# A change to a kernel

A Trainium2 kernel in raw Bass. Each change is traced through the code before it is run; then its result is given, and at the end why.

## The inputs

From the reference program:

~~~python
kernel_name = 'mk_gps_d1_gnn_r8_3a47c1'
~~~

The reference program's inputs, by name, type and shape:

~~~text
x: float32 [6250, 256]
src: int32 [200000]
dst: int32 [200000]
L0_gnn_W: float32 [256, 256]
L0_gnn_att_src: float32 [8, 32]
L0_gnn_att_dst: float32 [8, 32]
L0_gnn_bias: float32 [256]
L0_gnn_gamma: float32 [256]
L0_gnn_beta: float32 [256]
L0_mix_Wq: float32 [4, 256, 256]
L0_mix_Wk: float32 [4, 256, 256]
L0_mix_Wv: float32 [4, 256, 256]
L0_mix_Wo: float32 [4, 256, 256]
L0_mix_bo: float32 [4, 256]
L0_mix_ln1_g: float32 [4, 256]
L0_mix_ln1_b: float32 [4, 256]
L0_mix_W1: float32 [4, 256, 1024]
L0_mix_b1: float32 [4, 1024]
L0_mix_W2: float32 [4, 1024, 256]
L0_mix_b2: float32 [4, 256]
L0_mix_ln2_g: float32 [4, 256]
L0_mix_ln2_b: float32 [4, 256]
L0_ffn_gate_w: float32 [256, 8]
L0_ffn_gate_b: float32 [8]
L0_ffn_w1: float32 [8, 256, 1024]
L0_ffn_b1: float32 [8, 1024]
L0_ffn_w2: float32 [8, 1024, 256]
L0_ffn_b2: float32 [8, 256]
~~~

## The kernel

This version passes the check below. Parts that the changes do not touch are left out, as marked.

~~~python
import math
from contextlib import ExitStack
import concourse.bass as bass
from concourse import mybir
F32 = mybir.dt.float32
BF16 = mybir.dt.bfloat16
I32 = mybir.dt.int32
U32 = mybir.dt.uint32
U16 = mybir.dt.uint16
F32R = mybir.dt.float32r
ALU = mybir.AluOpType
ACT = mybir.ActivationFunctionType
AX = mybir.AxisListType
P = 125
D = 256
KC = D // 128
# ... lines 17 to 27 left out
        for i, sem in enumerate(self.sems):
# ... lines 29 to 36 left out
    def sb(self, name, shape, dt=F32):
        return self.ctx.enter_context(self.nc.sbuf_tensor(f"{self.stage}_{name}", shape, dt))
# ... lines 39 to 51 left out
    def sem(self, name):
        self.sems.append(self.nc.alloc_semaphore(f"{self.stage}_{name}"))
        return self.sems[-1]
# ... lines 55 to 57 left out
def seen(count):
    return count + 1
class Chain:
    def __init__(self, eng, sem):
        self.eng, self.sem, self.base, self.n = eng, sem, 0, 0
# ... lines 63 to 77 left out
    for _ in range(3):
# ... lines 79 to 97 left out
def split_high(dve, high, whole):
    return dve.tensor_copy(high.bitcast(F32R), whole)
def split_rest(dve, rest, whole, high):
    return dve.tensor_tensor(rest.bitcast(F32R), whole, high, ALU.subtract)
def product_of_parts(pe, out, lhs, rhs, start, stop):
    order = ((0, 0), (0, 1), (1, 0))
    for i, (a, b) in enumerate(order):
        last = pe.matmul(out, lhs[a].bitcast(F32R), rhs[b].bitcast(F32R), start=start and i == 0, stop=stop and i == len(order) - 1)
    return last
def row(vec, parts):
    return vec.rearrange("(a n) -> a n", a=1).broadcast_to([parts, vec.shape[0]])
def prepare(nc, io, dram, keep, NT):
    with ExitStack() as ctx:
# ... lines 111 to 125 left out
        x_loaded, w_loaded = k.sem("x_loaded"), k.sem("w_loaded")
# ... lines 127 to 143 left out
        def _(sp):
            sp.dma_start(x_all[:], io["x"].rearrange("(t p) d -> p t d", p=P)).then_inc(x_loaded, 16)
            sp.dma_start(w[:, :, 0:D], io["L0_gnn_W"].rearrange("(k p) d -> p k d", p=128)).then_inc(w_loaded, 16)
            for i, name in enumerate(("L0_gnn_att_src", "L0_gnn_att_dst")):
                sp.dma_start(att[:, i, :], row(io[name].rearrange("h d -> (h d)"), 128)).then_inc(w_loaded, 16)
# ... lines 149 to 172 left out
        def _(dve):
# ... lines 174 to 176 left out
            dve.wait_ge(w_loaded, seen(48))
# ... lines 178 to 234 left out
class Group:
    def __init__(self, i, j, k, layer, n_groups):
# ... lines 237 to 240 left out
        self.m_before = count(k - 1)
def pipeline(eng, layer, n_groups, steps):
    depth = max(lag for lag, _ in steps)
    def turn(k, j):
        for lag, f in steps:
            g = k - lag
            if isinstance(j, int) and not 0 <= g < n_groups:
                continue
            f(Group(g + 2 * j, j, g, layer, n_groups))
    pairs = (n_groups - depth) // 2
    for k in range(depth):
        turn(k, 0)
    with eng.Fori(0, pairs, 1) as j:
        turn(depth, j)
        turn(depth + 1, j)
    for k in range(depth + 2 * pairs, n_groups + depth):
        turn(k, 0)
def mix(nc, io, dram, keep, NT):
    N = io["x"].shape[0]
    L, _, FF = io["L0_mix_W1"].shape
    NG = NT // 2
    T2 = 2 * P
    FC = FF // 128
    SCALE = float(DH) ** -0.25
    uses = (NG // 2 + NG % 2, NG // 2)
    E_LOCAL = dram["src"].shape[1]
    with ExitStack() as ctx:
        k = Kit(nc, ctx, "mix")
        X = k.sb("X", [P, NT, D])
        at_w1 = 4 * (NT * D - 4 * KC * FF - 2 * FC * T2)
        (big, w1, w2, hL), (w1_high, w1_rest, w2_high, w2_rest, uT_high, uT_rest, hT_rest) = k.share(
            [("big", [128, NT, D]), ("w1", [128, KC, FF]), ("w2", [128, FC, D]), ("hL", [128, 2, KC, T2])],
            [("w1_high", [128, KC, FF]), ("w1_rest", [128, KC, FF]), ("w2_high", [128, FC, D]), ("w2_rest", [128, FC, D]),
             ("uT_high", [128, 2, FC, T2]), (None, at_w1), ("uT_rest", [128, 2, FC, T2]), (None, 4 * (4 * KC * FF // 2 - 2 * FC * T2)),
             ("hT_rest", [128, 2, KC, T2])])
# ... lines 276 to 280 left out
        b1 = k.sb("b1", [128, FC])
# ... lines 282 to 286 left out
        hT = k.sb("hT", [128, 2, KC, T2])
        kexp = k.sb("kexp", [128, 2, KC, T2])
# ... lines 289 to 298 left out
        wm = k.sb("wm", [128, KC, D])
# ... lines 300 to 304 left out
        hT_high = k.sb("hT_high", [128, 2, KC, T2])
        u_raw = kexp
# ... lines 307 to 309 left out
        def feat(bank):
            return bank[:, 0:KC * T2].rearrange("p (k n) -> p k n", k=KC)
        pair = lambda name: [k.sem(f"{name}{b}") for b in range(2)]
# ... lines 313 to 317 left out
        xhat_ready, xT_in_psum, hT_ready, h_stored = pair("xhat_ready"), pair("xT_in_psum"), pair("hT_ready"), pair("h_stored")
        k_in_psum, kmax_taken, k_copied = pair("k_in_psum"), pair("kmax_taken"), pair("k_copied")
        kbias_ready = k.sem("kbias_ready")
        h_loaded, kexp_ready, kx_in_psum, k_ready = pair("h_loaded"), pair("kexp_ready"), pair("kx_in_psum"), pair("k_ready")
        v_in_psum, v_ready, ctx_done = pair("v_in_psum"), pair("v_ready"), pair("ctx_done")
        ctx_ready, wm_in_psum, wm_ready = k.sem("ctx_ready"), k.sem("wm_in_psum"), k.sem("wm_ready")
        h_loaded2, q_in_psum, q_shifted, q_exped, q_ready = (pair(n) for n in ("h_loaded2_", "q_in_psum", "q_shifted", "q_exped", "q_ready"))
        qT_in_psum, qT_ready, attn_in_psum, attn_taken = pair("qT_in_psum"), pair("qT_ready"), pair("attn_in_psum"), pair("attn_taken")
        xhat2_ready, x1T_in_psum, h2T_ready = pair("xhat2_ready"), pair("x1T_in_psum"), pair("h2T_ready")
        up_in_psum, gelu_done = ([k.sem(f"{n}{f}") for f in range(FC // 2)] for n in ("up_in_psum", "gelu_done"))
        down_in_psum, down_taken = pair("down_in_psum"), pair("down_taken")
        bias_added = k.sem("bias_added")
        w_high_done, w_split = k.sem("w_high_done"), k.sem("w_split")
        h_high_done, h_split = pair("h_high_done"), pair("h_split")
        u_high_done, u_split = ([k.sem(f"{n}{f}") for f in range(FC // 2)] for n in ("u_high_done", "u_split"))
# ... lines 333 to 335 left out
        GB = 3
# ... lines 337 to 345 left out
        def _(sp):
            sp.dma_start(ie[:], dram["src"]).then_inc(src_loaded, 16)
            sp.dma_start(X[:], dram["res"][0].rearrange("(t p) d -> p t d", p=P)).then_inc(x_loaded, 16)
            with sp.Fori(0, L, 1) as l:
# ... lines 350 to 356 left out
                sp.dma_start(w1[:], io["L0_mix_W1"][ds(l, 1)].rearrange("l (k p) n -> p (l k) n", p=128)).then_inc(wb_loaded, 16)
                sp.dma_start(w2[:], io["L0_mix_W2"][ds(l, 1)].rearrange("l (k p) n -> p (l k) n", p=128)).then_inc(wb_loaded, 16)
                sp.dma_start(b2[:], io["L0_mix_b2"][ds(l, 1)][None].broadcast_to([P, 1, D])).then_inc(wb_loaded, 16)
                sp.dma_start(b1[:], io["L0_mix_b1"][ds(l, 1)].rearrange("l (k p) -> p (l k)", p=128),
# ... lines 361 to 365 left out
                for b in range(2):
                    wait_apart(sp, h_stored[b], seen((l + 1) * (16 * uses[b])), passed_sp)
                def load_h(g):
                    wait_apart(sp, v_in_psum[g.b], seen(g.m), passed_sp)
                    wait_apart(sp, q_in_psum[g.b], seen(l * uses[g.b]), passed_sp)
                    sp.dma_start(hL[:, g.b], dram["hT"][ds(g.i, 1)].rearrange("g p k n -> p (g k) n")).then_inc(h_loaded[g.b], 16)
                pipeline(sp, l, NG, [(0, load_h)])
                def load_h2(g):
                    wait_apart(sp, q_in_psum[g.b], seen(g.m), passed_sp)
                    wait_apart(sp, v_in_psum[g.b], seen((l + 1) * uses[g.b]), passed_sp)
# ... lines 376 to 378 left out
            for b in range(2):
                sp.wait_ge(kexp_ready[b], seen(L * uses[b]))
                sp.wait_ge(down_in_psum[b], seen(L * uses[b]))
# ... lines 382 to 386 left out
        def _(pool):
# ... lines 388 to 407 left out
            def store(r, b):
# ... lines 409 to 419 left out
            store(0, 0)
            gather(0, 2)
            store(0, 1)
            with pool.Fori(1, fills // GB, 1) as r:
                gather(r, 0)
                store(r - 1, 2)
                store_a(r - 1, GB)
                gather(r, 1)
                store(r, 0)
                gather(r, 2)
                store(r, 1)
            turns, rest = fills // GB, fills % GB
            if rest:
                gather(turns, 0)
            store(turns - 1, 2)
            store_a(turns - 1, GB)
            for b in range(rest):
                if b:
                    gather(turns, b)
                store(turns, b)
            if rest:
                store_a(turns, rest)
            for b in range(GB):
                pool.wait_ge(got_stored[b], (turns + (b < rest)) * 16)
            pool.wait_ge(got_a_stored, (turns + (rest > 0)) * 16)
# ... lines 445 to 448 left out
        def _(dve):
# ... lines 450 to 458 left out
            with dve.Fori(0, L, 1) as l:
# ... lines 460 to 471 left out
                def key_max(g):
                    dve.wait_ge(k_copied[g.b], seen(g.m + 1))
                    dve.tensor_reduce(kmaxs[:, :, ds(g.i, 1)], kT_all[:, :, ds(g.i * T2, T2)], AX.X, ALU.max).then_inc(kmax_taken[g.b], 1)
                for b in range(2):
                    dve.wait_ge(x1T_in_psum[b], seen(l * uses[b]))
                pipeline(dve, l, NG, [(0, norm(xhat_ready, xT_in_psum)), (2, key_max)])
                for b in range(2):
                    dve.wait_ge(kmax_taken[b], seen((l + 1) * uses[b]))
# ... lines 480 to 485 left out
                for b in range(2):
                    wait_apart(dve, q_exped[b], seen(l * uses[b]), passed_dve)
                pipeline(dve, l, NG, [(0, take_k)])
                for b in range(2):
                    dve.wait_ge(ctx_done[b], seen((l + 1) * uses[b]))
# ... lines 491 to 497 left out
                for kc in range(KC):
                    last = dve.tensor_scalar(wm[:, kc, :], ps[5][:, kc * D:(kc + 1) * D], krec[:, kc:kc + 1], None, ALU.mult)
# ... lines 500 to 518 left out
                def residual(banks, ready, taken, bias, sem):
                    def f(g):
# ... lines 521 to 526 left out
                        dve.tensor_tensor(rows, rows, bias[:].broadcast_to([P, 2, D]), ALU.add).then_inc(bias_added, 1)
# ... lines 528 to 535 left out
                for b in range(2):
                    dve.wait_ge(xT_in_psum[b], seen((l + 1) * uses[b]))
                dve.wait_ge(wb_loaded, seen((l + 1) * (16 * 4)))
                split_high(dve, w1_high[:], w1[:]).then_inc(w_high_done, 1)
                split_high(dve, w2_high[:], w2[:]).then_inc(w_high_done, 1)
                for i, (rest, whole, high) in enumerate(((w1_rest, w1, w1_high), (w2_rest, w2, w2_high))):
                    dve.wait_ge(w_high_done, seen(2 * l + i + 1))
                    split_rest(dve, rest[:], whole[:], high[:]).then_inc(w_split, 1)
                dve.wait_ge(w_split, seen(2 * l + 2))
                def split_h(g):
                    dve.wait_ge(h2T_ready[g.b], seen(g.m + 1))
                    split_high(dve, hT_high[:, g.b], hT[:, g.b]).then_inc(h_high_done[g.b], 1)
                    dve.wait_ge(h_high_done[g.b], seen(g.m + 1))
                    split_rest(dve, hT_rest[:, g.b], hT[:, g.b], hT_high[:, g.b]).then_inc(h_split[g.b], 1)
                def split_u(g):
                    n = dve.snap(l * NG + g.i)
                    def high(f):
                        dve.wait_ge(gelu_done[f], seen(n + 1))
                        split_high(dve, uT_high[:, g.b, 2 * f:2 * f + 2], u_raw[:, f % 2]).then_inc(u_high_done[f], 1)
                    def rest(f):
                        dve.wait_ge(u_high_done[f], seen(n + 1))
                        pair_f = slice(2 * f, 2 * f + 2)
                        split_rest(dve, uT_rest[:, g.b, pair_f], u_raw[:, f % 2], uT_high[:, g.b, pair_f]).then_inc(u_split[f], 1)
                    dve.wait_ge(down_in_psum[g.b], seen(g.m))
                    high(0)
                    for f in range(1, FC // 2):
                        high(f)
                        rest(f - 1)
                    rest(FC // 2 - 1)
                pipeline(dve, l, NG, [(0, norm(xhat2_ready, x1T_in_psum)), (1, split_h), (4, residual(6, down_in_psum, down_taken, b2, res2_done)), (2, split_u)])
# ... lines 566 to 569 left out
        def _(pe):
            ident = keep["ident"]
            pe.wait_ge(const_ready, seen(4))
            with pe.Fori(0, L, 1) as l:
                def all_of(sems, layers):
                    for b in range(2):
                        pe.wait_ge(sems[b], seen(layers * uses[b]))
# ... lines 577 to 581 left out
                def by_node(bank, lhs, w, first=True, last_half=True):
                    for t in range(2):
                        for kc in range(KC):
                            last = pe.matmul(tok(bank)[:, t, :], lhs[:, kc, t * P:(t + 1) * P], w[:, kc, :], start=(kc == 0), stop=(kc == KC - 1))
                    return last
                all_of(h2T_ready, l)
                for f in range(FC // 2):
# ... lines 589 to 617 left out
                def context(g):
                    pe.wait_ge(k_ready[g.b], seen(g.m + 1))
                    pe.wait_ge(v_ready[g.b], seen(g.m + 1))
                    for t in range(2):
                        for kc in range(KC):
                            half = slice(kc * 128, (kc + 1) * 128)
# ... lines 624 to 641 left out
                def attend(g):
# ... lines 643 to 645 left out
                    by_node(ps[6 + g.b], qT[:, g.b], wm).then_inc(attn_in_psum[g.b], 1)
# ... lines 647 to 655 left out
                def down(g):
                    pe.wait_ge(down_taken[g.b], seen(g.m))
                    n = pe.snap(l * NG + g.i)
                    for f in range(FC // 2):
                        pe.wait_ge(u_split[f], seen(n + 1))
                    for t in range(2):
                        for f in range(FC):
                            lhs = [u[:, g.b, f, t * P:(t + 1) * P] for u in (uT_high, uT_rest)]
                            last = product_of_parts(pe, tok(ps[6 + g.b])[:, t, :], lhs, (w2_high[:, f, :], w2_rest[:, f, :]), f == 0, f == FC - 1)
                    last.then_inc(down_in_psum[g.b], 1)
                def up(g):
                    pe.wait_ge(h_split[g.b], seen(g.m + 1))
                    n = pe.snap(l * NG + g.i)
                    for f in range(FC):
                        if f % 2 == 0:
                            pe.wait_ge(gelu_done[f // 2], seen(n))
                        for kc in range(KC):
                            lhs = [w[:, kc, f * 128:(f + 1) * 128] for w in (w1_high, w1_rest)]
                            last = product_of_parts(pe, feat(ps[2 + f // 2])[:, f % 2, :], lhs, (hT_high[:, g.b, kc, :], hT_rest[:, g.b, kc, :]),
                                                    kc == 0, kc == KC - 1)
                        if f % 2:
                            last.then_inc(up_in_psum[f // 2], 1)
                pe.wait_ge(w_split, seen((l + 1) * 2))
                pipeline(pe, l, NG, [(0, x1_transposes), (1, up), (2, down)])
        @block.scalar
        def _(act):
            with act.Fori(0, L, 1) as l:
                def all_of(sems, layers):
                    for b in range(2):
                        act.wait_ge(sems[b], seen(layers * uses[b]))
                act.wait_ge(wa_loaded, seen((l + 1) * (16 * 9)))
                for f in range(FC // 2):
                    act.wait_ge(up_in_psum[f], seen(l * NG))
                all_of(down_in_psum, l)
                def take_hT(which, in_psum, done, ready):
                    def f(g):
                        act.wait_ge(in_psum[g.b], seen(g.m + 1))
                        done(g)
                        for kc in range(KC):
                            last = act.activation(hT[:, g.b, kc, :], feat(ps[g.b])[:, kc, :], ACT.Identity,
                                                  bias=ln[:, which + 1, kc:kc + 1], scale=ln[:, which, kc:kc + 1])
                        last.then_inc(ready[g.b], 1)
                    return f
                def hT_stored(g):
                    act.wait_ge(k_in_psum[g.b], seen(g.m))
                    act.wait_ge(h_stored[g.b], seen(g.m * 16))
                def copy_k(g):
                    act.wait_ge(k_in_psum[g.b], seen(g.m + 1))
                    act.activation(kT_all[:, :, ds(g.i * T2, T2)], feat(ps[2 + g.b]), ACT.Copy).then_inc(k_copied[g.b], 1)
                pipeline(act, l, NG, [(0, take_hT(0, xT_in_psum, hT_stored, hT_ready)), (1, copy_k)])
                all_of(attn_in_psum, l)
                all_of(qT_in_psum, l)
                all_of(k_copied, l + 1)
                act.wait_ge(kbias_ready, seen(l + 1))
                def exp_k(g):
                    act.wait_ge(kx_in_psum[g.b], seen(g.m))
                    for kc in range(KC):
                        last = act.activation(kexp[:, g.b, kc, None, :], kT_all[:, kc:kc + 1, ds(g.i * T2, T2)], ACT.Exp, bias=kbias[:, kc:kc + 1], scale=SCALE,
                                              accum_out=ksums[:, kc, ds(g.i, 1)])
                    last.then_inc(kexp_ready[g.b], 1)
                def take_v(g):
                    act.wait_ge(v_in_psum[g.b], seen(g.m + 1))
                    act.wait_ge(ctx_done[g.b], seen(g.m))
                    act.activation(vt[:, g.b], tok(ps[2 + g.b]), ACT.Copy).then_inc(v_ready[g.b], 1)
                pipeline(act, l, NG, [(0, exp_k), (1, take_v)])
                all_of(ctx_done, l + 1)
                all_of(kx_in_psum, l + 1)
                def take_qT(g):
                    act.wait_ge(qT_in_psum[g.b], seen(g.m + 1))
                    act.wait_ge(attn_in_psum[g.b], seen(g.m))
                    act.activation(qT[:, g.b], feat(ps[2 + g.b]), ACT.Copy).then_inc(qT_ready[g.b], 1)
                def exp_q(g):
                    act.wait_ge(q_shifted[g.b], seen(g.m + 1))
                    act.wait_ge(qT_in_psum[g.b], seen(g.m))
                    act.activation(qe[:, g.b], qs[:, g.b], ACT.Exp, scale=SCALE).then_inc(q_exped[g.b], 1)
                pipeline(act, l, NG, [(2, take_qT), (0, exp_q)])
                all_of(k_in_psum, l + 1)
                for b in range(2):
                    act.wait_ge(h_stored[b], seen((l + 1) * (16 * uses[b])))
                act.wait_ge(wb_loaded, seen((l + 1) * (16 * 4)))
                all_of(down_in_psum, l)
                def h2T_used(g):
                    pass
                def gelu(g):
# ... lines 740 to 746 stand in the diff
                pipeline(act, l, NG, [(0, take_hT(2, x1T_in_psum, h2T_used, h2T_ready)), (1, gelu)])
def segments(nc, io, dram, keep, NT, plan_steps):
    N = io["x"].shape[0]
    E = io["src"].shape[0]
    EL = E // P
    CH = 500
    NC = E // CH
    SP_ = 110
    SC = plan_steps // SP_
    with ExitStack() as ctx:
        k = Kit(nc, ctx, "seg")
        AE = k.sb("AE", [P, EL, HEADS])
        dst = k.sb("dst", [P, EL], I32)
        pen = k.sb("pen", [P, EL])
        endT, carryT = k.sb("endT", [HEADS, P]), k.sb("carryT", [HEADS, P])
        firsts, lasts = k.sb("firsts", [HEADS, P], I32), k.sb("lasts", [HEADS, P], I32)
        joins, whole, pen8 = k.sb("joins", [HEADS, P]), k.sb("whole", [HEADS, P]), k.sb("pen8", [HEADS, P])
        start_row = k.sb("start_row", [1, NC], I32)
        starts = k.sb("starts", [P, NC], I32)
        junk = k.sb("junk", [P, CH])
        node = k.sb("node", [P, NT])
        count1, count2 = k.sb("count1", [P, NT]), k.sb("count2", [P, NT])
        chunk_f, chunk_i = k.sb("chunk_f", [P, NT]), k.sb("chunk_i", [P, NT], U32)
        rows = k.sb("rows", [P, NT, CH], I32)
        r0, r1 = k.sb("r0", [P, NT]), k.sb("r1", [P, NT])
        end_f = k.sb("end_f", [P, 1])
        last_f, last_i = k.sb("last_f", [P, NT]), k.sb("last_i", [P, NT], U32)
        part_f, part_i = k.sb("part_f", [P, NT]), k.sb("part_i", [P, NT], U32)
        bounds = k.sb("bounds", [P, P - 1])
        m_scan, m_carry = k.sb("m_scan", [P, NT, HEADS]), k.sb("m_carry", [P, NT, HEADS])
        spans, empty = k.sb("spans", [P, NT]), k.sb("empty", [P, NT])
        pair_v = k.sb("pair_v", [P, NT, 2 * HEADS])
        blk = k.sb("blk", [1, NT + 1])
        blk_i = k.sb("blk_i", [1, NT], I32)
        blk_row = k.sb("blk_row", [1, 3, NT])
        blk_all = k.sb("blk_all", [SP_, 3 * NT])
        step = k.sb("step", [SP_, SC])
        hit = k.sb("hit", [SP_, SC, NT])
        st_b, st_e, st_f = k.sb("st_b", [SP_, SC]), k.sb("st_e", [SP_, SC]), k.sb("st_f", [SP_, SC])
        plan = k.sb("plan", [SP_, 2, SC], I32)
        ones_row, zero_row = k.sb("ones_row", [1, NT]), k.sb("zero_row", [1, NT])
        n = {name: k.sem(name) for name in (
            "edges_loaded", "ends_loaded", "starts_loaded", "starts_spread", "iotas_ready", "done", "scanned", "scan_stored", "ends_ready",
            "carry_ready", "carry_stored", "chunks_ready", "rowptr_ready", "rowptr_stored", "rowptr_loaded",
            "last_ready", "blk_ready", "blk_spread", "plan_ready", "plan_stored", "plan_loaded")}
        for name in ("rows_gathered", "m_gathered"):
            n[name] = k.gather_sem(name)
        block = k.start()
        @block.sync
        def _(sp):
            sp.dma_start(start_row[:], io["dst"].rearrange("(a c e) -> a c e", a=1, e=CH)[:, :, 0],
                         allow_slow_non_contiguous=True).then_inc(n["starts_loaded"], 16)
            sp.dma_start(dst[:], io["dst"].rearrange("(p c) -> p c", p=P)).then_inc(n["edges_loaded"], 16)
            sp.dma_start(AE[:], dram["a_edge"].rearrange("p (c h) -> p c h", h=HEADS)).then_inc(n["edges_loaded"], 16)
            for tile, c in ((firsts, 0), (lasts, EL - 1)):
                sp.dma_start(tile[:], io["dst"].rearrange("(a p c) -> a p c", a=1, p=P)[:, :, c].broadcast_to([HEADS, P]),
                             allow_slow_non_contiguous=True).then_inc(n["ends_loaded"], 16)
            sp.wait_ge(n["rowptr_ready"], seen(1))
            sp.dma_start(dram["rowptr"][0:N].rearrange("(t p) -> p t", p=P), r0[:], allow_slow_non_contiguous=True).then_inc(n["rowptr_stored"], 16)
            sp.dma_start(dram["rowptr"][N:N + 1].rearrange("(a b) -> a b", a=1), end_f[0:1, :]).then_inc(n["rowptr_stored"], 16)
            sp.wait_ge(n["rowptr_stored"], seen(32))
            sp.dma_start(r1[:], dram["rowptr"][1:N + 1].rearrange("(t p) -> p t", p=P), allow_slow_non_contiguous=True).then_inc(n["rowptr_loaded"], 16)
            sp.dma_start(blk[:, 0:NT], dram["rowptr"][0:N].rearrange("(a t p) -> a t p", a=1, p=P)[:, :, 0],
# ... lines 810 to 932 left out
def aggregate(nc, io, dram, keep, NT, plan_steps):
    W = D + HEADS
    R = 4
    with ExitStack() as ctx:
# ... lines 937 to 964 left out
        def in_turns(eng, parts):
            depth = max(lag for lag, _, _ in parts)
            first = -(-depth // R) * R
            regs = [[eng.alloc_register(name=f"{k.stage}_{f.__name__}{b}") for b in range(R)] if field is not None else None for _, f, field in parts]
            def turns(i, j, n):
                for (lag, _, field), to in zip(parts, regs):
                    if field is not None:
                        q = lag % R
                        eng.load(to, plan[q:q + 1, field, ds(R * j + max(i - lag + q, 0), R)])
                for b in range(n):
                    for (lag, f, field), to in zip(parts, regs):
                        step = i + b - lag
# ... lines 977 to 983 left out
            for i in range(plan_steps, plan_steps + depth, R):
                turns(i, 0, min(R, plan_steps + depth - i))
# ... lines 986 to 1058 left out
        def _(act):
# ... lines 1060 to 1063 left out
            def exps(r, b):
                act.wait_ge(z_ready[b], seen(r + 1))
                act.activation(msg[:, b, :, D:W], msg[:, b, :, D:W], ACT.Relu, scale=-1.0).then_inc(z_below[b], 1)
# ... lines 1067 to 1074 left out
def combine_and_route(nc, io, dram, keep, NT, CAP, SLOTS):
    N = io["x"].shape[0]
    W = D + HEADS
    NX = io["L0_ffn_gate_w"].shape[1]
    BIG = float(1 << 20)
    PIECES = -(-NX * SLOTS * D // (128 * 2048))
    with ExitStack() as ctx:
# ... lines 1082 to 1090 left out
        gate_w, gate_b = k.sb("gate_w", [128, KC, NX]), k.sb("gate_b", [P, 1, NX])
# ... lines 1092 to 1094 left out
        logits, e, hot = k.sb("logits", [P, NT, NX]), k.sb("e", [P, NT, NX]), k.sb("hot", [P, NT, NX])
        expert_no = k.sb("expert_no", [P, 1, NX])
        total, upto = k.sb("total", [P, NT, NX]), k.sb("upto", [P, NT, NX])
        ones_row = k.sb("ones_row", [P, NT])
        col = {c: k.sb(f"col_{c}", [P, NT]) for c in ("top", "sum", "rec", "pick", "pos", "kept", "late", "slot")}
# ... lines 1100 to 1108 left out
        pair = lambda name: [k.sem(f"{name}{b}") for b in range(2)]
        h_copied, hT_in_psum, hT_ready, gate_done = pair("h_copied"), pair("hT_in_psum"), pair("hT_ready"), pair("gate_done")
        block = k.start()
        @block.sync
        def _(sp):
# ... lines 1114 to 1122 left out
            size = NX * SLOTS * D
# ... lines 1124 to 1135 left out
        def _(pool):
# ... lines 1137 to 1140 left out
            pool.iota(expert_no[:, 0, :], pattern=[[1, NX]], base=0, channel_multiplier=0, allow_small_or_imprecise_dtypes=True).then_inc(n["consts"], 1)
# ... lines 1142 to 1147 left out
            for t in range(NT):
                pool.indirect_dma_start(dram["buf"], bass.IndirectOffsetOnAxis(ap=slot_i[:, t:t + 1], axis=0), rows[:, t, 0:D], None,
                                        bounds_check=NX * SLOTS - 1, oob_is_err=False).then_inc(n["scattered"], 16)
            pool.wait_ge(n["scattered"], NT * 16)
        @block.vector
        def _(dve):
# ... lines 1154 to 1201 left out
            def by_token(ap):
                return ap[:, :, None].broadcast_to([P, NT, NX])
            link(tt(logits[:], ps_gate[:, 0:NT * NX].rearrange("p (t x) -> p t x", x=NX), gate_b[:].broadcast_to([P, NT, NX]), ALU.add))
# ... lines 1205 to 1211 left out
            link(stt(out=hot[:], in0=hot[:], scalar=float(NX), in1=expert_no[:].broadcast_to([P, NT, NX]), op0=ALU.mult, op1=ALU.add))
            link(dve.tensor_reduce(col["pick"][:], hot[:], AX.X, ALU.min))
            tt(hot[:], expert_no[:].broadcast_to([P, NT, NX]), by_token(col["pick"]), ALU.is_equal).then_inc(n["hot_ready"], 1)
            link(tt(col["rec"][:], col["rec"][:], col["top"][:], ALU.mult))
            dve.wait_ge(n["pos_in_psum"], seen(1))
            link(dve.tensor_copy(total[:], ps_tot[:, 0:NT * NX].rearrange("p (t x) -> p t x", x=NX)))
            for x in range(NX):
# ... lines 1219 to 1221 left out
            link(tt(upto[:], upto[:], ps_pos[:, 0:NT * NX].rearrange("p (t x) -> p t x", x=NX), ALU.add))
            dve.wait_ge(n["hot_ready"], seen(1))
            link(tt(upto[:], upto[:], hot[:], ALU.mult))
            link(dve.tensor_reduce(col["pos"][:], upto[:], AX.X, ALU.add))
            link(ts(col["pos"][:], col["pos"][:], -1.0, None, ALU.add))
            link(ts(col["kept"][:], col["pos"][:], float(CAP), None, ALU.is_lt))
            link(ts(col["late"][:], col["pos"][:], float(CAP), BIG, ALU.is_ge, ALU.mult))
            link(ts(col["slot"][:], col["pick"][:], float(SLOTS), None, ALU.mult))
            link(tt(col["pos"][:], col["pos"][:], col["late"][:], ALU.add))
            link(tt(col["late"][:], col["slot"][:], col["pos"][:], ALU.add))
            dve.tensor_copy(slot_i[:], col["late"][:]).then_inc(n["slot_ready"], 1)
            link(ts(col["pos"][:], col["pos"][:], float(CAP - 1), None, ALU.min))
            link(tt(col["slot"][:], col["slot"][:], col["pos"][:], ALU.add))
            link(dve.tensor_copy(keep["slot"][:], col["slot"][:]))
            link(tt(keep["weight"][:], col["rec"][:], col["kept"][:], ALU.mult))
        @block.tensor
        def _(pe):
            pe.wait_ge(n["consts"], seen(6))
            pe.wait_ge(n["vecs_loaded"], seen(16 * 5))
            for ready, what, bank, done in (("out_ready", acc, ps_sum, "sum_in_psum"), ("squared", rows, ps_sq, "sq_in_psum")):
                pe.wait_ge(n[ready], seen(1))
                pe.matmul(bank[:, 0:D], ones[:], what[:, 0, 0:D], start=True, stop=False)
                with pe.Fori(1, NT - 1, 1) as t:
                    pe.matmul(bank[:, 0:D], ones[:], what[:, ds(t, 1), 0:D], start=False, stop=False, skip_group_check=True)
                pe.matmul(bank[:, 0:D], ones[:], what[:, NT - 1, 0:D], start=False, stop=True).then_inc(n[done], 1)
            with pe.Fori(0, NT // 2, 1) as g:
                for b in range(2):
                    pe.wait_ge(h_copied[b], seen(g + 1))
                    pe.wait_ge(hT_ready[b], seen(g))
                    for kc in range(KC):
                        last = pe.transpose(ps_t[b][:, kc, :], h_tile[:, b, kc * 128:(kc + 1) * 128], keep["ident"][0:P, 0:P])
                    last.then_inc(hT_in_psum[b], 1)
                for b in range(2):
                    pe.wait_ge(hT_ready[b], seen(g + 1))
                    for kc in range(KC):
                        last = pe.matmul(ps_gate[:, ds((2 * g + b) * NX, NX)], hT[:, b, kc, :], gate_w[:, kc, :], start=(kc == 0), stop=(kc == KC - 1))
                    last.then_inc(gate_done[b], 1)
            pe.wait_ge(n["hot_ready"], seen(1))
            flat = hot[:].rearrange("p t x -> p (t x)")
            pe.matmul(ps_pos[:, 0:NT * NX], upper[:], flat, start=True, stop=True)
            pe.matmul(ps_tot[:, 0:NT * NX], ones[:], flat, start=True, stop=True).then_inc(n["pos_in_psum"], 1)
        @block.scalar
        def _(act):
            act.wait_ge(n["z_ready"], seen(1))
            act.activation(p_self[:], z[:], ACT.Exp).then_inc(n["p_ready"], 1)
            act.wait_ge(n["centred"], seen(1))
            act.activation(rows[:, :, 0:D], acc[:, :, 0:D], ACT.Square).then_inc(n["squared"], 1)
            with act.Fori(0, NT // 2, 1) as g:
                for b in range(2):
                    act.wait_ge(n["h_ready"], seen(2 * g + b + 1))
                    act.wait_ge(hT_in_psum[b], seen(g))
                    act.activation(h_tile[:, b, None, :], rows[:, ds(2 * g + b, 1), 0:D], ACT.Copy).then_inc(h_copied[b], 1)
                for b in range(2):
                    act.wait_ge(hT_in_psum[b], seen(g + 1))
                    act.wait_ge(gate_done[b], seen(g))
                    act.activation(hT[:, b], ps_t[b], ACT.Copy).then_inc(hT_ready[b], 1)
            act.wait_ge(n["e_in"], seen(1))
            act.activation(e[:], logits[:], ACT.Exp).then_inc(n["e_out"], 1)
def experts(nc, io, dram, keep, TILE, SLOTS):
    NX, _, FF = io["L0_ffn_w1"].shape
    FC = FF // 128
    T2 = 2 * TILE
    CX = SLOTS // T2
    assert NX % 2 == 0 and CX % 2 == 0 and CX * T2 == SLOTS
    TURN = 2 * CX
    with ExitStack() as ctx:
# ... lines 1288 to 1295 stand in the diff
        ps_y = [k.ps(f"ps_y{b}", [128, 512])[0:TILE].rearrange("p (t d) -> p t d", t=2) for b in range(2)]
# ... lines 1297 to 1302 stand in the diff
        ybuf = dram["ybuf"].rearrange("(c t p) d -> c p t d", t=2, p=TILE)
        class Chunk:
            def __init__(self, i, r):
# ... lines 1306 to 1312 stand in the diff
                for lag, f in steps:
                    if r is None and not 0 <= i - lag < NX * CX:
                        continue
                    f(Chunk(i - lag, 0 if r is None else r))
# ... lines 1317 to 1327 stand in the diff
            def load_weights(x, slot, before):
                for b in range(2):
                    sp.wait_ge(y_ready[b], seen(before))
                one = ds(x, 1)
                sp.dma_start(w1[:, slot], io["L0_ffn_w1"][one].rearrange("x (k p) n -> p (x k) n", p=128)).then_inc(w_loaded[slot], 16)
                sp.dma_start(w2[:, slot], io["L0_ffn_w2"][one].rearrange("x (k p) n -> p (x k) n", p=128)).then_inc(w_loaded[slot], 16)
                sp.dma_start(b1[:, slot], io["L0_ffn_b1"][one].rearrange("x (k p) -> p (x k)", p=128),
                             allow_slow_non_contiguous=True).then_inc(w_loaded[slot], 16)
                sp.dma_start(b2[:, slot], io["L0_ffn_b2"][one][None].broadcast_to([TILE, 1, D])).then_inc(w_loaded[slot], 16)
            def load(c):
                if c.k == 0:
                    load_weights(0, 0, 0)
                if c.k % CX == 2 and c.k // CX != NX - 1:
                    e = c.k // CX
                    load_weights(e + 1 + 2 * c.r, (e + 1) % 2, e * (CX // 2) + CX * c.r)
                sp.wait_ge(tokT_in_psum[c.b], seen(c.m))
                sp.dma_start(tok[:, c.b], buf[ds(c.i, 1)].rearrange("c p t d -> p (c t) d")).then_inc(tok_loaded[c.b], 16)
# ... lines 1345 to 1351 stand in the diff
        def _(dve):
            def take(c):
# ... lines 1354 to 1360 stand in the diff
                pe.wait_ge(tok_loaded[c.b], seen((c.m + 1) * 16))
                pe.wait_ge(tokT_ready[c.b], seen(c.m))
                for kc in range(KC):
                    for t in range(2):
                        last = pe.transpose(ps_t[c.b][:, kc, t * TILE:(t + 1) * TILE], tok[:, c.b, t, kc * 128:(kc + 1) * 128], keep["ident"][0:TILE, 0:TILE])
                last.then_inc(tokT_in_psum[c.b], 1)
# ... lines 1367 to 1389 stand in the diff
                act.wait_ge(tokT_in_psum[c.b], seen(c.m + 1))
# ... lines 1391 to 1403 stand in the diff
        k = Kit(nc, ctx, "coll")
        x1, got = k.sb("x1", [P, NT, D]), k.sb("got", [P, NT, D])
        bound, real, finite, clean = (k.sb(n, [P, 2, D], dt) for n, dt in (("bound", F32), ("real", F32), ("finite", F32), ("clean", F32)))
        n = {name: k.sem(name) for name in ("x1_loaded", "stored")}
        gathered = [k.gather_sem(f"gathered{i}") for i in range(NT // 2)]
        done = k.sem("done")
        ready = k.sem("ready")
        block = k.start()
        x1_v = dram["x1"].rearrange("(t p) d -> p t d", p=P)
        out_v = out.rearrange("(t p) d -> p t d", p=P)
        @block.sync
        def _(sp):
            sp.dma_start(x1[:], x1_v).then_inc(n["x1_loaded"], 16)
            with sp.Fori(0, NT // 2, 1) as g:
                sp.wait_ge(ready, seen(g + 1))
                sp.dma_start(out_v[:, ds(2 * g, 2), :], x1[:, ds(2 * g, 2), :]).then_inc(n["stored"], 16)
            sp.wait_ge(n["stored"], seen(NT // 2 * 16))
        @block.gpsimd
        def _(pool):
            for t in range(NT):
                pool.indirect_dma_start(got[:, t, :], None, dram["ybuf"], bass.IndirectOffsetOnAxis(ap=keep["slot"][:, t:t + 1], axis=0)).then_inc(gathered[t // 2], 16)
        @block.vector
        def _(dve):
            c = Chain(dve, done)
            link = c.link
            dve.wait_ge(n["x1_loaded"], seen(16))
            for g in range(NT // 2):
                rows = got[:, 2 * g:2 * g + 2, :]
                dve.wait_ge(gathered[g], 32)
                link(dve.tensor_tensor(rows, rows, keep["weight"][:, 2 * g:2 * g + 2, None].broadcast_to([P, 2, D]), ALU.mult))
                c.step(dve.tensor_scalar(bound[:], rows, 1.0e4, -1.0e4, ALU.min, ALU.max))
                c.step(dve.tensor_tensor(real[:], rows, rows, ALU.is_equal))
                c.step(dve.tensor_scalar(finite[:], rows, 0.0, 0.0, ALU.mult, ALU.is_equal))
                link(dve.memset(clean[:], 0.0))
                link(dve.copy_predicated(clean[:], real[:].bitcast(U32), bound[:]))
                link(dve.copy_predicated(clean[:], finite[:].bitcast(U32), rows))
                link(dve.tensor_tensor(x1[:, 2 * g:2 * g + 2, :], x1[:, 2 * g:2 * g + 2, :], clean[:], ALU.add))
                dve.sem_inc(ready, 1)
def graph_block_kernel(nc, io, out):
    N = io["x"].shape[0]
    NT = N // P
    E = io["src"].shape[0]
    depth = io["L0_mix_Wq"].shape[0]
    NX = io["L0_ffn_gate_w"].shape[1]
    CAP = max(1, -(-5 * N // (4 * NX)))
    TILE = -(-CAP // 8)
    SLOTS = 8 * TILE
    plan_steps = -(-(E // 512 + NT) // 110) * 110
    def scratch(name, shape, dt=F32):
        return nc.dram_tensor(name, shape, dt, kind="Internal").ap()
    dram = {
        "src": io["src"].bitcast(U32).rearrange("(p c) -> p c", p=P),
        "res": scratch("res_dram", (1, N, D)),
        "mix_out": scratch("mix_dram", (N, D)),
        "node_rows": scratch("node_rows_dram", (N, D + HEADS)),
        "a_edge": scratch("a_edge_dram", (P, E // P * HEADS)),
        "scan": scratch("scan_dram", (E, HEADS)),
        "carry": scratch("carry_dram", (P, HEADS)),
        "rowptr": scratch("rowptr_dram", (N + 1,)),
        "plan": scratch("plan_dram", (2, plan_steps), I32),
        "edge_rows": scratch("edge_rows_dram", (E + 512, D + HEADS)),
        "dst_pad": scratch("dst_pad_dram", (E + 512,), U16),
        "acc": scratch("acc_dram", (N, D + HEADS)),
        "x_plus_xn": scratch("x_plus_xn_dram", (N, D)),
        "x1": scratch("x1_dram", (N, D)),
        "buf": scratch("buf_dram", (NX * SLOTS, D)),
        "ybuf": scratch("ybuf_dram", (NX * SLOTS, D)),
        "hT": scratch("hT_dram", (NT // 2, 128, KC, 2 * P)),
    }
    with ExitStack() as ctx:
        k = Kit(nc, ctx, "keep")
        keep = {
# ... lines 1476 to 1480 left out
            "slot": k.sb("slot", [P, NT], U32),
# ... lines 1482 to 1488 left out
        experts(nc, io, dram, keep, TILE, SLOTS)
# ... lines 1490 to 1505 left out
~~~

## The check

Each version is built for the chip and then run in the instruction-level simulator with its race detector on. The run must end, and the outputs must be finite and agree with the reference within bounds. A version can fail by a data race, a semaphore race, a deadlock, NaN or inf, wrong values, a read of memory that it has not written, or a refusal by the build. The simulator fills memory that was never written with NaN and refuses most reads of bytes that still belong to an earlier tile. The race detector takes semaphore waits and drains, with what follows from them, as order. Queue order serves between TensorE's matmuls and transposes, except in the row-tile case below; on another engine it does not order a compute instruction's write after an earlier compute instruction's read, whatever the distance. It also counts as data races, when nothing orders them, two engines on one PSUM bank and 32-partition quadrant, reads included; two matmuls from different row tiles of one tiling mode into one bank and quadrant; and two Pool instructions in which different Q7 cores both read or both write the same 16 partitions, the cores being counted from each operand's start partition. A wait on an engine's compute instruction covers its earlier compute instructions. Most reads of SBUF or PSUM bytes last written under another tensor's name are refused, padding included.

## Change 1, to the kernel above

~~~diff
--- before.py
+++ after.py
@@ -740,7 +740,7 @@
                     n = act.snap(l * NG + g.i)
                     for f in range(FC // 2):
                         act.wait_ge(up_in_psum[f], seen(n + 1))
-                        act.wait_ge(u_split[(f + 2) % 4], seen(n + (f >= 2)))
+                        act.wait_ge(u_split[(f + 2) % (FC // 2)], seen(n + (f >= 2)))
                         for h in range(2):
                             last = act.activation(u_raw[:, f % 2, h, :], feat(ps[2 + f])[:, h, :], ACT.Gelu, bias=b1[:, 2 * f + h:2 * f + h + 1])
                         last.then_inc(gelu_done[f], 1)
@@ -1288,8 +1288,12 @@
         k = Kit(nc, ctx, "exp")
         w1, w2 = k.sb("w1", [128, 2, KC, FF]), k.sb("w2", [128, 2, FC, D])
         b1, b2 = k.sb("b1", [128, 2, FC]), k.sb("b2", [TILE, 2, 1, D])
+        w1_high, w1_rest = (k.sb(n, [128, 2, KC, FF]) for n in ("w1_high", "w1_rest"))
+        w2_high, w2_rest = (k.sb(n, [128, 2, FC, D]) for n in ("w2_high", "w2_rest"))
         tok, tokT = k.sb("tok", [TILE, 2, 2, D]), k.sb("tokT", [128, 2, KC, T2])
-        uT = k.sb("uT", [128, FC, T2])
+        tokT_high, tokT_rest = (k.sb(n, [128, 2, KC, T2]) for n in ("tokT_high", "tokT_rest"))
+        u_raw = k.sb("u_raw", [128, 2, 2, T2])
+        uT_high, uT_rest = (k.sb(n, [128, 2, FC, T2]) for n in ("uT_high", "uT_rest"))
         y = k.sb("y", [TILE, 2, 2, D])
         ps_t = [k.ps(f"ps_t{b}", [128, 512])[:, 0:KC * T2].rearrange("p (k n) -> p k n", k=KC) for b in range(2)]
         ps_u = [k.ps(f"ps_u{f}", [128, 512])[:, 0:KC * T2].rearrange("p (k n) -> p k n", k=2) for f in range(FC // 2)]
@@ -1297,6 +1301,8 @@
         pair = lambda name: [k.sem(f"{name}{b}") for b in range(2)]
         w_loaded, tok_loaded, tokT_in_psum, tokT_ready = pair("w_loaded"), pair("tok_loaded"), pair("tokT_in_psum"), pair("tokT_ready")
         u_in_psum, relu_done = ([k.sem(f"{n}{f}") for f in range(FC // 2)] for n in ("u_in_psum", "relu_done"))
+        w_high_done, w_split, tok_high_done, tok_split = pair("w_high_done"), pair("w_split"), pair("tok_high_done"), pair("tok_split")
+        u_high_done, u_split = ([k.sem(f"{n}{f}") for f in range(FC // 2)] for n in ("u_high_done", "u_split"))
         y_in_psum, y_ready, y_stored = pair("y_in_psum"), pair("y_ready"), pair("y_stored")
         block = k.start()
         buf = dram["buf"].rearrange("(c t p) d -> c p t d", t=2, p=TILE)
@@ -1306,7 +1312,6 @@
                 self.k, self.r = i, r
                 self.i = TURN * r + i
                 self.b, self.m = i % 2, (TURN // 2) * r + i // 2
-                self.m_before = (TURN // 2) * r + (i - 1) // 2
                 self.wb, self.wm = (i // CX) % 2, r + i // TURN
         def run(*steps):
             def turn(i, r):
@@ -1317,11 +1322,13 @@
             return turn
         def loop(eng, *steps):
             turn = run(*steps)
-            turn(0, None)
+            depth = max(lag for lag, _ in steps)
+            for i in range(depth):
+                turn(i, None)
             with eng.Fori(0, NX // 2 - 1, 1) as r:
-                for i in range(1, TURN + 1):
+                for i in range(depth, TURN + depth):
                     turn(i, r)
-            for i in range(NX * CX - TURN + 1, NX * CX + 1):
+            for i in range(NX * CX - TURN + depth, NX * CX + depth):
                 turn(i, None)
         @block.sync
         def _(sp):
@@ -1345,7 +1352,7 @@
             def store(c):
                 sp.wait_ge(y_ready[c.b], seen(c.m + 1))
                 sp.dma_start(ybuf[ds(c.i, 1)].rearrange("c p t d -> p (c t) d"), y[:, c.b]).then_inc(y_stored[c.b], 16)
-            loop(sp, (0, load), (1, store))
+            loop(sp, (0, load), (3, store))
             for b in range(2):
                 sp.wait_ge(y_stored[b], seen(NX * CX // 2 * 16))
         @block.vector
@@ -1354,7 +1361,39 @@
                 dve.wait_ge(y_in_psum[c.b], seen(c.m + 1))
                 dve.wait_ge(y_stored[c.b], seen(c.m * 16))
                 dve.tensor_tensor(y[:, c.b], ps_y[c.b], b2[:, c.wb].broadcast_to([TILE, 2, D]), ALU.add).then_inc(y_ready[c.b], 1)
-            loop(dve, (1, take))
+            def split_weights(x, r):
+                slot, uses = x % 2, r + x // 2
+                dve.wait_ge(w_loaded[slot], seen((uses + 1) * 64))
+                split_high(dve, w1_high[:, slot], w1[:, slot]).then_inc(w_high_done[slot], 1)
+                split_high(dve, w2_high[:, slot], w2[:, slot]).then_inc(w_high_done[slot], 1)
+                dve.wait_ge(w_high_done[slot], seen(uses * 2 + 1))
+                split_rest(dve, w1_rest[:, slot], w1[:, slot], w1_high[:, slot]).then_inc(w_split[slot], 1)
+                dve.wait_ge(w_high_done[slot], seen(uses * 2 + 2))
+                split_rest(dve, w2_rest[:, slot], w2[:, slot], w2_high[:, slot]).then_inc(w_split[slot], 1)
+            def next_weights(c):
+                if c.k % CX == CX - 1 and c.k // CX != NX - 1:
+                    split_weights(c.k // CX + 1, c.r)
+            def split_tok(c):
+                dve.wait_ge(tokT_ready[c.b], seen(c.m + 1))
+                split_high(dve, tokT_high[:, c.b], tokT[:, c.b]).then_inc(tok_high_done[c.b], 1)
+                dve.wait_ge(tok_high_done[c.b], seen(c.m + 1))
+                split_rest(dve, tokT_rest[:, c.b], tokT[:, c.b], tokT_high[:, c.b]).then_inc(tok_split[c.b], 1)
+            def split_u(c):
+                def high(f):
+                    dve.wait_ge(relu_done[f], seen(c.i + 1))
+                    split_high(dve, uT_high[:, c.b, 2 * f:2 * f + 2], u_raw[:, f % 2]).then_inc(u_high_done[f], 1)
+                def rest(f):
+                    dve.wait_ge(u_high_done[f], seen(c.i + 1))
+                    quarter = slice(2 * f, 2 * f + 2)
+                    split_rest(dve, uT_rest[:, c.b, quarter], u_raw[:, f % 2], uT_high[:, c.b, quarter]).then_inc(u_split[f], 1)
+                dve.wait_ge(y_in_psum[c.b], seen(c.m))
+                high(0)
+                for f in range(1, FC // 2):
+                    high(f)
+                    rest(f - 1)
+                rest(FC // 2 - 1)
+            split_weights(0, 0)
+            loop(dve, (0, split_tok), (3, take), (1, split_u), (0, next_weights))
         @block.tensor
         def _(pe):
             def transposes(c):
@@ -1367,23 +1406,24 @@
             def down(c):
                 pe.wait_ge(y_ready[c.b], seen(c.m))
                 for f in range(FC // 2):
-                    pe.wait_ge(relu_done[f], seen(c.i + 1))
+                    pe.wait_ge(u_split[f], seen(c.i + 1))
                 for t in range(2):
                     for f in range(FC):
-                        last = pe.matmul(ps_y[c.b][:, t, :], uT[:, f, t * TILE:(t + 1) * TILE], w2[:, c.wb, f, :], start=(f == 0), stop=(f == FC - 1))
+                        lhs = [u[:, c.b, f, t * TILE:(t + 1) * TILE] for u in (uT_high, uT_rest)]
+                        last = product_of_parts(pe, ps_y[c.b][:, t, :], lhs, [w[:, c.wb, f, :] for w in (w2_high, w2_rest)], f == 0, f == FC - 1)
                 last.then_inc(y_in_psum[c.b], 1)
             def up(c):
-                pe.wait_ge(w_loaded[c.wb], seen((c.wm + 1) * 64))
-                pe.wait_ge(tokT_ready[c.b], seen(c.m + 1))
+                pe.wait_ge(w_split[c.wb], seen((c.wm + 1) * 2))
+                pe.wait_ge(tok_split[c.b], seen(c.m + 1))
                 for f in range(FC):
                     if f % 2 == 0:
                         pe.wait_ge(relu_done[f // 2], seen(c.i))
                     for kc in range(KC):
-                        last = pe.matmul(ps_u[f // 2][:, f % 2, :], w1[:, c.wb, kc, f * 128:(f + 1) * 128], tokT[:, c.b, kc, :],
-                                         start=(kc == 0), stop=(kc == KC - 1))
+                        lhs = [w[:, c.wb, kc, f * 128:(f + 1) * 128] for w in (w1_high, w1_rest)]
+                        last = product_of_parts(pe, ps_u[f // 2][:, f % 2, :], lhs, [x[:, c.b, kc, :] for x in (tokT_high, tokT_rest)], kc == 0, kc == KC - 1)
                     if f % 2:
                         last.then_inc(u_in_psum[f // 2], 1)
-            loop(pe, (0, transposes), (1, down), (0, up))
+            loop(pe, (0, transposes), (1, up), (2, down))
         @block.scalar
         def _(act):
             def take_T(c):
@@ -1391,13 +1431,13 @@
                 act.activation(tokT[:, c.b], ps_t[c.b], ACT.Copy).then_inc(tokT_ready[c.b], 1)
             def relu(c):
                 act.wait_ge(w_loaded[c.wb], seen((c.wm + 1) * 64))
-                act.wait_ge(y_in_psum[1 - c.b], seen(c.m_before + 1))
                 for f in range(FC // 2):
                     act.wait_ge(u_in_psum[f], seen(c.i + 1))
+                    act.wait_ge(u_split[(f + 2) % (FC // 2)], seen(c.i + (f >= 2)))
                     for h in range(2):
-                        last = act.activation(uT[:, 2 * f + h, :], ps_u[f][:, h, :], ACT.Relu, bias=b1[:, c.wb, 2 * f + h:2 * f + h + 1])
+                        last = act.activation(u_raw[:, f % 2, h, :], ps_u[f][:, h, :], ACT.Relu, bias=b1[:, c.wb, 2 * f + h:2 * f + h + 1])
                     last.then_inc(relu_done[f], 1)
-            loop(act, (0, take_T), (0, relu))
+            loop(act, (0, take_T), (1, relu))
 def collect(nc, io, dram, keep, NT, out):
     LARGEST = 3.4028234663852886e38
     with ExitStack() as ctx:
~~~

### Trace

1. The diff in order.
 - mix gelu: the modulus of the `u_split` index changes from 4 to `FC // 2`.
 - experts buffers: `w1_high/rest`, `w2_high/rest`, `tokT_high/rest`, `u_raw` and `uT_high/rest` are added, and `uT` goes.
 - Semaphores: `w_high_done`, `w_split`, `tok_high_done`, `tok_split`, `u_high_done` and `u_split` are added.
 - `Chunk.m_before` is removed.
 - `loop` takes a general depth.
 - SP: the store lag goes from 1 to 3.
 - DVE: splits of weights, tokens and u are added; the lag of `take` goes from 1 to 3.
 - PE: three products per matmul; `up` has lag 1 and `down` lag 2.
 - ACT: relu writes `u_raw` at lag 1, waits on `u_split`, and loses its `y_in_psum` wait.

2. The mix index. With `FC // 2` = 4, `(f + 2) % 4` is the same expression. The pattern of `u_raw[:, f % 2]` and banks `ps[2 + f]` with `ps[6 + b]` fits four pairs, so nothing changes there.

3. Constants of experts. `SLOTS = 8 * TILE` and `T2 = 2 * TILE`, so `CX` = 4 and `TURN` = 8. Chunk k belongs to expert k // 4, has b = k % 2 and m = k // 2 at r = 0.

4. Loop coverage. Prologue turns are 0..depth-1, the Fori body is i = depth..depth+7, and the tail runs from `NX*CX - 8 + depth` to `NX*CX + depth - 1`. For SP and DVE, depth = 3: turns 0, 1, 2, then 3..10 at r = 0, then 11..18 at r = 1 as i = 3..10. With NX = 4 the Fori makes one trip and the tail starts at 11. No chunk is skipped or repeated.

5. Operand legality and first writes. `split_high` is a DVE copy from SBUF to SBUF through a `bitcast(F32R)` output, and `split_rest` is a subtract. `product_of_parts` reads SBUF high and rest parts into fp32 PSUM. `w1_high` is written by `split_weights(0, 0)` before the DVE loop, and PE waits `w_split >= seen(2)`. `tokT_high/rest` precede `tok_split`, and `uT_high/rest` precede `u_split`. Every new name has a writer before its reader.

6. Could `u_raw` be overwritten before both split reads? relu at f = 0 waits `u_split[2] >= seen(c.i)`, that is, the previous chunk's f = 2 rest, the last reader of half 0. At f = 2 it waits `u_split[0] >= seen(c.i + 1)`, this chunk's f = 0 rest. DVE issues high(0), high(1), rest(0), high(2): rest(0) comes before high(2) asks for relu f = 2. This closes both the race and a cycle inside the chunk.

7. Could `uT_high[:, b]` be overwritten while `down` reads it? `split_u(c)` waits `y_in_psum[b] >= seen(c.m)`, set by `down` of chunk k-2. DVE turn k+1 needs `down(k-2)`, which PE runs at turn k after `up(k-1)`. `up(k-1)` needs `split_tok(k-1)` from DVE turn k-1. No cycle there.

8. Could weight parts be overwritten early? `next_weights` at k = 4e+3 writes slot (e+1) % 2, last read by `down(4e-1)`. DVE ran `take(4e-1)` at turn 4e+2, after waiting for its `y_in_psum`. A wait on one PE instruction covers its earlier ones, so the overwrite is ordered.

9. Raw weight reload: does SP's wait still fit the longer lag? `load(c)` does, in this order, `if c.k % CX == 2 and c.k // CX != NX - 1: ... load_weights(...)`, then `sp.wait_ge(tokT_in_psum...)`, then the `tok` DMA. `load_weights` first runs `sp.wait_ge(y_ready[b], seen(before))` for both b.
 - k = 2: e = 0 and before = 0, so it passes at once.
 - k = 6: e = 1 and before = 1 * 2 + 0 = 2. `y_ready[1] >= seen(2)` needs the takes of chunks 1 and 3.

10. When does `take(3)` run? DVE steps are `(0, split_tok), (3, take), (1, split_u), (0, next_weights)`, executed in that order within a turn by `for lag, f in steps`. `take(3)` is therefore in turn 6, after `split_tok(6)`. Turn 5 gives `take(2)` and turn 4 gives `take(1)`, so before turn 6 `y_ready[1]` has one increment from `take`.

11. What does `split_tok(6)` need? `dve.wait_ge(tokT_ready[0], seen(4))`: chunk 6 has m = 3. That comes from ACT `take_T(6)`, which waits `tokT_in_psum[0] >= seen(4)`. PE `transposes(6)` produces that after `tok_loaded[0] >= seen(64)`. The fourth load on b = 0 is the `tok` DMA of `load(6)`, which SP issues after its `load_weights` waits.

12. The circle for chunk 6: SP waits for `take(3)`; DVE has `take(3)` behind `split_tok(6)`; that waits for ACT's copy; the copy waits for the PE transpose; the transpose waits for a DMA that SP has not issued. Can another increment break it? After `k.start()`, `y_ready` is incremented only by `take`, and the loads on b = 0 are chunks 0, 2, 4 and 6, so three DMAs give 48, not 64. Before the change `take` had lag 1, so `take(3)` sat in turn 4 and the wait was satisfiable.

13. Does the k = 6 branch run? It needs k // 4 = 1 != NX - 1, so NX > 2. NX is even, and the kernel carries a Fori over `NX // 2 - 1` and reload arithmetic with `2 * c.r`, which have a purpose only for NX of 4 or more. With such an NX the first body trip at i = 6 meets the circle.

14. Space. With FF = 1024 the four weight parts add 64 KiB to 32 KiB; u and token parts add some tens of KiB at most with TILE up to 128. The sum is near 155 KiB plus keep, under about 208 KiB. PSUM tiles are unchanged: 2 + 4 + 2 = 8 banks. The build has no evident reason to refuse for space.

15. Weighing. The new buffers are guarded against races. The wait of step 9 against the lag-3 `take` stops SP, DVE, ACT and PE on every schedule at chunk 6, before any output is stored. The forecast is a hang.

Verdict before the run: it deadlocks (chance of passing: 5 in 100).

### Result

The version deadlocked.

~~~text
DeadlockException: Deadlock detected!
simulate(): machine quiescent with 8 timeline(s) still parked — deadlock:
  Core 0: SP waits for DVE, DVE waits for ACT, ACT waits for PE, PE waits for SP.
  The program has branches, so an instruction said to be still to come may never run.
  Core 0: SP is stuck at I-10244 (FusedRegOps, just before kernel.py:1339): exp_y_ready1 (Sem135) is 2 and must be >= 3. DVE I-6752 (TensorTensor, kernel.py:1363) adds 1 on each pass of its loop, and DVE is stuck in that loop at I-6807; 7 more instructions would add to it.
  Core 0: DVE is stuck at I-6807 (TensorCopy, kernel.py:99): exp_tokT_ready0 (Sem106) is 4 and must be >= 5. ACT I-9046 (Activation, kernel.py:1431) adds 1 on each pass of its loop, and ACT is stuck in that loop at I-9134; 6 more instructions would add to it.
  Core 0: ACT is stuck at I-9134 (Activation, kernel.py:1431): exp_tokT_in_psum0 (Sem104) is 4 and must be >= 5. PE I-7208 (Matmult, kernel.py:1404) adds 1 on each pass of its loop, and PE is stuck in that loop at I-7686; 6 more instructions would add to it.
  Core 0: PE is stuck at I-7686 (EventSemaphore, just before kernel.py:1404): exp_tok_loaded0 (Sem102) is 49 and must be >= 65. SP I-6474 (DMACopy, kernel.py:1351) adds 16 on each pass of its loop, and SP is stuck in that loop at I-10244; 5 more instructions would add to it.
  ... the rest is left out
~~~

## Trying a fix

Steps 9 to 12 found this circle: SP's `exp_y_ready1` at 2, needing 3, is `seen(2)` at k = 6 lacking `take(3)`; `exp_tok_loaded0` at 49, needing 65, lacks the token DMA behind it. The reload must follow the turn whose `take` frees the slot.

~~~diff
--- before.py
+++ after.py
@@ -1345,5 +1345,5 @@
                 if c.k == 0:
                     load_weights(0, 0, 0)
-                if c.k % CX == 2 and c.k // CX != NX - 1:
+                if c.k % CX == CX - 1 and c.k // CX != NX - 1:
                     e = c.k // CX
                     load_weights(e + 1 + 2 * c.r, (e + 1) % 2, e * (CX // 2) + CX * c.r)
~~~

At k = 4e + 3 the reload needs `take(4e - 1)`, which sits in DVE turn 4e + 2, and `store(4e - 1)` has already waited for it. `next_weights` in DVE turn 4e + 3 runs after this load is issued. The body now reloads at i = 3 and 7 and the tail once, so every expert is loaded once. `b2` stays guarded. The remaining risk is a fault in later experts that the deadlock hid. Chance of passing: 88 in 100.

The patched version passed the check.

The run confirms that the reload fits at k = 4e + 3 and that the deadlock hid no second fault that this check finds; the patched version was not run on a chip. The patch cures the fault: the wait on `y_ready` still guards `b2`, but now follows the turn that satisfies it. It gives up one turn of lead, since the reload and `next_weights` now share a turn number. The sentence that the reload "must follow the turn" is too strict: by the printed code, `load_weights` placed behind the token DMA of the same `load` would also let `split_tok(6)` and then `take(3)` run. That order was not run.

## Why change 1 failed

The deciding rule comes from the code: each engine reaches its waits in program order, and after `k.start()` `y_ready` rises only in `take`. Before the change, `(1, take)` put the last needed take in turn 4e, two turns ahead of the reload at k = 4e + 2. A chip should hang too, since the hang-debugging page of the Trainium skill lists unsatisfiable semaphore waits as a usual kernel-level cause; not run there.

The trace in hindsight. The forecast was right, by the real cause; steps 9 to 12 decided it, and the patched version's pass bears them out.

Step 13 inferred NX from the loop's purpose. The result bears this out, because SP, DVE, ACT and PE are reported stuck in their loops, and a loop pass needs NX of at least 4. Step 14 took FF = 1024, the last size of `L0_ffn_w1` in the input list; the program did build. Step 15's "before any output is stored" holds only for the kernel's `out`: SP turns 3 to 5 issue the stores of chunks 0 to 2 into `ybuf` before the stop.

To carry over. When a change alters the lags or the order of pipeline steps, list each engine's steps in program order and check that no wait for a new item stands before the release of an old item that the new item's producer needs first.
